# A change to a kernel

A Trainium2 kernel in raw Bass. Each change is traced through the code before it is run; then its result is given, and at the end why.

## The inputs

The reference program's inputs, by name, type and shape:

~~~text
x: float32 [8, 256, 512]
ctx_2048: float32 [8, 256, 512]
L0_attn_Wq: float32 [512, 2048]
L0_attn_Wk: float32 [512, 512]
L0_attn_Wv: float32 [512, 512]
L0_attn_Wo: float32 [2048, 512]
L0_attn_bo: float32 [512]
L0_xattn_ssm_kernel: float32 [32, 512]
L0_xattn_D: float32 [32]
L0_ffn_w_gate_up: float32 [4096, 512]
L0_ffn_w_proj: float32 [512, 2048]
~~~

## The kernel

This version passes the check below. Parts that the changes do not touch are left out, as marked.

~~~python
from contextlib import ExitStack
import concourse.bass as bass
import numpy as np
from concourse import mybir
F32 = mybir.dt.float32
F16 = mybir.dt.float16
BF16 = mybir.dt.bfloat16
I32 = mybir.dt.int32
ALU = mybir.AluOpType
ACT = mybir.ActivationFunctionType
AX_X = mybir.AxisListType.X
AX_XY = mybir.AxisListType.XY
ABSMAX = bass.bass_isa.ReduceOp.absmax
P = 128
B, S, D = 8, 256, 512
TT = S // P
DB = D // P
NH, NG, DH = 32, 8, 64
REP = NH // NG
QT, KT = NH // 2, NG // 2
KV = NG * DH
CB = NH * DH // P
CAUSAL = S + P
HM, HD = 32, 8
ND = HD // 2 + 1
WRAP = HD + ND - 1
LB = D // P
HID = 4 * D
HB = HID // P
GROUP = 64
AHEAD = 4
WQT = (2 * HID * D + D * HID) // (P * 512) // B
GUT = 2 * HID // P // B
LN_EPS = 1e-5
RMS_EPS = float(np.finfo(np.float32).eps)
ACT_SCALE = 2.0 ** 8
W_TOP = 2.0 ** 13
V_DOWN = 2.0 ** -17
SQ = 32
Q_PIECES, O_PIECES = 4, 8
CAP = 30.0
SLOPES = [float(np.float32(2.0) ** np.float32(-(h + 1) * 8.0 / NH)) for h in range(NH)]
def decoder_layer(nc, x, ctx_pairs, wq, wk, wv, wo, bo, kern, dcoef, w_gu, w_p, rope_cos, rope_sin, dist, ident, head_rows, out):
    x2_d = nc.dram_tensor("x2_scratch", (B * S, D), F32).ap()
    kpad_d = nc.dram_tensor("kernel_padded", (HM, P + D), F32).ap()
    guq_d = nc.dram_tensor("gate_up_ternary", (2 * HID, D), BF16).ap()
    pq_d = nc.dram_tensor("proj_ternary", (D, HID), BF16).ap()
# ... lines 48 to 54 left out
    with ExitStack() as stack:
        def sem(name):
            return stack.enter_context(nc.semaphore(name))
        def sb_in(where):
            return lambda name, shape, dt=F32: where.enter_context(nc.sbuf_tensor(name, shape, dt))
        sb = sb_in(stack)
        bank = stack.enter_context(nc.psum_tensor("bank", [P, 8, 512], F32))
# ... lines 62 to 67 left out
        with ExitStack() as p1:
# ... lines 69 to 71 left out
            hT_hi = sb1("hT_hi", [P, DB, S], F16)
            hT_lo = sb1("hT_lo", [P, DB, S], F16)
            xin = sb1("xin", [P, TT, D])
            wo_raw = sb1("wo_raw", [P, 2, CB // O_PIECES, D])
            ctx_hi = sb1("ctx_hi", [P, CB, S], F16)
            ctx_lo = sb1("ctx_lo", [P, CB, S], F16)
            xres = sb1("xres", [P, TT, D])
            region_o = sb1("region_o", [P, CB * D])
            qT1 = sb1("qT1", [P, QT, S])
            kz = sb1("kz", [P, KT, 2, S])
            v1 = sb1("v1", [P, TT, NG, P])
            parts = sb1("parts", [P, 2, 2, 2, S])
            region_c = sb1("region_c", [P, 3 * REP * CAUSAL])
            cos_s = sb1("cos_s", [P, S])
            sin_s = sb1("sin_s", [P, S])
            dist_s = sb1("dist_s", [P, CAUSAL])
            bo_s = sb1("bo_s", [P, D])
            head_rows_s = sb1("head_rows_s", [P, 2])
            rsum = sb1("rsum", [P, 2 * S])
            rsumT = sb1("rsumT", [P, 2 * S])
            rinv = sb1("rinv", [P, 2 * S // SQ])
# ... lines 93 to 96 left out
            wpow = sb1("wpow", [P, 4])
            winv = sb1("winv", [P, 4])
            wscale = sb1("wscale", [P, 4])
            undo_k = sb1("undo_k", [P, 2])
            undo_qk = sb1("undo_qk", [P, 2])
            undo_o = sb1("undo_o", [P, 1])
            dcol = sb1("dcol", [HM, 1])
            gsum = sb1("gsum", [P, WQT, 512 // GROUP])
# ... lines 105 to 147 left out
        sc = region_c[:].rearrange("p (n h c) -> p n h c", n=3, h=REP)
        kpad = w_bf[0:HM].rearrange("p t n -> p (t n)").bitcast(F32)[:, 0:P + D]
        wffn_parts = wffn[:].rearrange("p t n -> p (t n)").bitcast(BF16).rearrange("p (v t n) -> p v t n", v=2, t=WQT)
        w_by, w_ternary = wffn_parts[:, 0], wffn_parts[:, 1]
        I_K, I_V, I_Q, I_O = range(4)
        q_cols = [slice(c * (NH * DH // Q_PIECES), (c + 1) * (NH * DH // Q_PIECES)) for c in range(Q_PIECES)]
        o_rows = [slice(c * (CB // O_PIECES), (c + 1) * (CB // O_PIECES)) for c in range(O_PIECES)]
        k_cols, v_cols = slice(NH * DH, NH * DH + KV), slice(NH * DH + KV, NH * DH + 2 * KV)
        W_PIECES = {
# ... lines 157 to 161 left out
        FIRST = {I_K: 0, I_V: 1, I_Q: 2, I_O: 2 + Q_PIECES}
        consts_in = sem("consts_in")
        ident_in = sem("ident_in")
        rope_in = sem("rope_in")
# ... lines 166 to 171 left out
        wpiece_done = sem("wpiece_done")
        wmax_done = sem("wmax_done")
        wtop_done = sem("wtop_done")
        wscale_step = sem("wscale_step")
# ... lines 176 to 178 left out
        wo_lo_done = sem("wo_lo_done")
        undo_done = sem("undo_done")
# ... lines 181 to 187 left out
        t_filled = sem("t_filled")
# ... lines 189 to 192 left out
        q_filled = sem("q_filled")
        k_parts = sem("k_parts")
        k_summed = sem("k_summed")
        k_ready = sem("k_ready")
        v_ready = sem("v_ready")
        q_parts = sem("q_parts")
        q_ready = sem("q_ready")
        sc_filled = sem("sc_filled")
        biased = sem("biased")
        tanh_done = sem("tanh_done")
# ... lines 203 to 252 left out
        down_filled = sem("down_filled")
        y_done = sem("y_done")
        out_stored = sem("out_stored")
        N_ROPE, N_CONST = 3, 2
        QUANT_STORES = 16 * (1 + WQT - GUT)
        STEPS = NG + 2
        PREP_AT, TURN_AT = 0, 1
        WO_SCALED = O_PIECES // 2
        OUT_AT, TURN3_AT = 1, 4
        QUANT_STEPS = 11
        THRESHOLDS, DIGITS = 4, 8
        TURN = 512
        GU_TURNS = 2 * HID // TURN
        TURNS = GU_TURNS + HID // TURN
        K_BANK = 4
        def pv_bank(g):
            return 0 if g in (1, 3, 5) else 2 if g == NG - 1 else 6
        passed = sem("passed")
        def wait_apart(eng, signal, value):
            eng.wait_ge(signal, value)
            eng.sem_inc(passed, 1)
        block = stack.enter_context(nc.Block())
        @block.sync
        def _(sp):
            def load_x(b):
                sp.dma_start(xin[:], x_t[b]).then_inc(xin_in, 16)
            def load_residual(b):
                sp.dma_start(xres[:], x_t[b]).then_inc(xres_in, 16)
            def load_ffn(b):
                sp.dma_start(wffn[:, 0:GUT, :], gu_t[b]).then_inc(wffn_in, 16)
                sp.dma_start(wffn[:, GUT:WQT, :].rearrange("p a (c d) -> p (a c) d", d=S), p_t[b]).then_inc(wffn_in, 16)
            def store_ffn(b):
                sp.wait_ge(quant_step, QUANT_STEPS * (b + 1))
                sp.dma_start(guq_t[b], w_ternary[:, 0:GUT, :]).then_inc(quant_stored, 16)
                for t in range(WQT - GUT):
                    sp.dma_start(pq_t[b, :, 2 * t:2 * t + 2, :],
                                 w_ternary[:, GUT + t, :].rearrange("p (c d) -> p c d", d=S)).then_inc(quant_stored, 16)
            def store_x2(b):
                sp.wait_ge(x2_ready, TT * (b + 1))
                sp.dma_start(x2_t[b], xres[:]).then_inc(x2_stored, 16)
            def load_piece(n, dst, src):
                sp.dma_start(dst, src).then_inc(w_in[n], 16)
# ... lines 295 to 297 left out
            load_piece(FIRST[I_V], wv_raw, wv.rearrange("(k p) n -> p k n", p=P))
            sp.dma_start(cos_s[:], rope_cos).then_inc(rope_in, 16)
            sp.dma_start(sin_s[:], rope_sin).then_inc(rope_in, 16)
            sp.dma_start(head_rows_s[:], head_rows).then_inc(rope_in, 16)
            for c in range(Q_PIECES):
                load_piece(FIRST[I_Q] + c, wq_raw[:, :, q_cols[c]], wq.rearrange("(k p) n -> p k n", p=P)[:, :, q_cols[c]])
            sp.dma_start(dist_s[:], dist).then_inc(consts_in, 16)
# ... lines 305 to 307 left out
            def load_wo(c):
                sp.dma_start(wo_raw[:, c % 2], wo.rearrange("(k p) n -> p k n", p=P)[:, o_rows[c], :]).then_inc(wo_in[c % 2], 16)
            load_wo(0)
            load_wo(1)
            sp.wait_ge(t_filled, TT)
            load_x(1)
            sp.wait_ge(kpad_step, 2)
            sp.dma_start(kpad_d, kpad).then_inc(kpad_stored, 16)
            sp.wait_ge(kpad_stored, 16)
            for c in range(2, O_PIECES + 2):
                sp.wait_ge(wpiece_done, Q_PIECES + c - 1)
                load_wo(c % O_PIECES)
            load_residual(0)
            load_ffn(0)
            for c in range(2, O_PIECES):
                sp.wait_ge(wo_lo_done, c - 1)
                load_wo(c)
            def load_head(h, p):
                src = bass.AP(kpad_d.tensor, h * (P + D) + 1, [[1, P], [1, D]])
                sp.dma_start(toep[:, p, :], src).then_inc(toep_in[p], 16)
                sp.dma_start(cpair[:, p], ctx_pairs[h]).then_inc(toep_in[p], 16)
            def turn_over(b):
                store_x2(b - 1)
                sp.wait_ge(x2_stored, 16 * b)
                load_residual(b)
                store_ffn(b - 1)
                sp.wait_ge(quant_stored, QUANT_STORES * b)
                load_ffn(b)
            with sp.Fori(1, B - 1) as b:
                sp.wait_ge(t_filled, TT * (b + 1))
                load_x(b + 1)
                turn_over(b)
            def load_x2(tiles):
                rows = x2_d[tiles.start * P:tiles.stop * P]
                sp.dma_start(x2r[:, tiles, :], rows.rearrange("(n p) d -> p n d", p=P)).then_inc(x2r_in, 16)
            sp.wait_ge(v_filled, TT * B)
# ... lines 344 to 361 left out
        def _(pe):
# ... lines 363 to 402 left out
                    mm.then_inc(v_filled, 1)
            def scores(b, g, first):
                if g == 0:
                    pe.wait_ge(k_ready, 2 * (b + 1))
                if g % 2 == 0:
                    pe.wait_ge(q_ready, NG * b + g + 2)
                if g:
                    pe.wait_ge(biased, NG * b + g)
                elif not first:
                    pe.wait_ge(pv_free, (NG + 1) * b)
                for h in range(REP):
                    q = qT1[:, REP * (g // 2) + h, :]
                    pe.matmul(bank[:, 2 + h, 0:S], kz[:, g // 2, g % 2, 0:P], q, start=True, stop=True)
                    mm = pe.matmul(bank[:, 2 + h, S:CAUSAL], kz[:, g // 2, g % 2, P:S], q[:, P:S], start=True, stop=True)
                    mm.then_inc(sc_filled, 1)
            def values(b, g, last):
                pe.wait_ge(masked, NG * b + g + 1)
# ... lines 420 to 443 left out
            def attend(b, first=False, last=False):
                for step in range(STEPS):
                    if step < NG:
                        scores(b, step, first)
                    if step < TT and not first:
                        output(b - 1, step)
                    if step >= 2:
                        values(b, step - 2, last)
                    if step == NG and not last:
                        project_keys(b + 1)
                    if step == NG + 1 and not last:
                        project_queries(b + 1, range(0, 2))
                    if step == TURN_AT and not last:
                        for i in range(TT):
                            turn(b + 1, i)
                if not last:
                    project_queries(b + 1, range(2, NG))
                    project_values(b + 1)
# ... lines 462 to 572 left out
        def _(act):
            def high(b, i):
                act.wait_ge(t_filled, TT * b + i + 1)
                act.activation(hT_hi[:, :, i * P:(i + 1) * P], bank[:, i, :].rearrange("p (k s) -> p k s", k=DB),
                               ACT.Copy, scale=ACT_SCALE).then_inc(hT_hi_done, 1)
            def project(b, at=0):
                for i in range(TT):
                    act.wait_ge(v_filled, TT * b + i + 1)
                    act.activation(v1[:, i, :, 0:DH], bank[:, at + i, :].rearrange("p (g c) -> p g c", g=NG),
                                   ACT.Copy, scale=V_DOWN).then_inc(v_ready, 1)
            def high_weight(n, c):
                raw, hi, _ = W_PIECES[n][c]
                act.wait_ge(wscale_step, 4 * (n + 1))
                if n == I_O:
                    act.wait_ge(wo_in[c % 2], 16 * (O_PIECES // 2 + c // 2 + 1))
                    act.activation(raw, raw, ACT.Copy, scale=wscale[:, n:n + 1]).then_inc(wo_scaled, 1)
                    act.wait_ge(wo_scaled, c + 1)
                    act.copy(hi, raw).then_inc(w_hi_done, 1)
                else:
                    act.activation(hi, raw, ACT.Copy, scale=wscale[:, n:n + 1]).then_inc(w_hi_done, 1)
            def take_sums(b, g, first):
                for o in range(2):
                    act.wait_ge(pv_filled, 2 * (NG * b + g) + o + 1)
                    if o == 0 and (g or not first):
                        act.wait_ge(rsum_turned, NG * b + g)
                    last = act.copy(rsum[o * DH:(o + 1) * DH], bank[DH:P, pv_bank(g) + o, :])
                last.then_inc(sums_copied, 1)
            def high_ctx(b, g):
                act.wait_ge(pv_free, (NG + 1) * b + g + 2)
                act.activation(ctx_hi[:, 2 * g:2 * g + 2, :], ctx32[:, g % 2], ACT.Copy).then_inc(ctx_hi_done, 1)
            def round_share(f):
                act.wait_ge(wffn_in, 32 * (f + 1))
                act.copy(w_bf[:], wffn[:]).then_inc(w_rounded, 1)
            def spread(f, what, step):
# ... lines 607 to 609 left out
            def attend(b, first=False, last=False):
                for step in range(STEPS):
                    if step == 0 and not first:
                        round_share(b - 1)
                    if step == 1 and not first:
                        spread(b - 1, gscale, DIGITS)
                    if step >= 3:
                        take_sums(b, step - 3, first)
                    if step < NG:
                        s = sc[:, step % 3].rearrange("p h c -> p (h c)")
                        act.wait_ge(biased, NG * b + step + 1)
                        act.activation(s, s, ACT.Tanh, scale=1.0 / (DH ** 0.5 * CAP)).then_inc(tanh_done, 1)
                        act.wait_ge(tanh_done, NG * b + step + 1)
                        act.activation(s, s, ACT.Exp, scale=CAP).then_inc(exp_done, 1)
                    if step == 0 and not first:
                        spread(b - 1, gthr, THRESHOLDS)
                    if first and WO_SCALED < step <= WO_SCALED + O_PIECES // 2:
                        for c in range(2):
                            high_weight(I_O, 2 * (step - WO_SCALED - 1) + c)
                    if step >= 4:
                        high_ctx(b, step - 4)
                    if step == TURN_AT and not last:
                        for i in range(TT):
                            high(b + 1, i)
                take_sums(b, NG - 1, first)
                high_ctx(b, NG - 2)
                high_ctx(b, NG - 1)
                if not last:
                    project(b + 1)
            high_weight(I_K, 0)
            for i in range(TT):
# ... lines 641 to 643 left out
            project(0, at=2)
            for c in range(Q_PIECES):
                high_weight(I_Q, c)
            act.wait_ge(w_lo_done, FIRST[I_O])
            attend(0, first=True)
            with act.Fori(1, B - 1) as b:
                attend(b)
# ... lines 651 to 716 left out
        def _(dve):
# ... lines 718 to 724 left out
            def prepare(b):
                dve.wait_ge(xin_in, 16 * (b + 1))
                for i in range(TT):
                    statistics(xin[:, i, :], i, TT * b + i)
            def prepared(b):
                for i in range(TT):
                    standardise(xin[:, i, :], xin[:, i, :], i, b, ln_done)
# ... lines 732 to 736 left out
            def rotate(n, u, cos, sin, parts_done):
                src = bank[:, u, :].rearrange("p (t s) -> p t s", t=2)
                def table(t, rows):
                    return t[rows].unsqueeze(1).to_broadcast([rows.stop - rows.start, 2, S])
                dve.tensor_tensor(parts[:, n, 0], src, table(cos, slice(0, P)), ALU.mult)
                lower, upper = slice(0, DH), slice(DH, P)
                dve.tensor_tensor(parts[lower, n, 1], src[upper], table(sin, upper), ALU.mult)
                dve.tensor_tensor(parts[upper, n, 1], src[lower], table(sin, lower), ALU.mult).then_inc(parts_done, 1)
            def rotate_keys(b, first=False):
                if not first:
                    dve.wait_ge(q_ready, NG * b)
                for u in range(2):
                    dve.wait_ge(k_filled, 2 * b + u + 1)
                    rotate(u, K_BANK + u, cos_s, sin_s, k_parts)
            def sum_keys(b):
                for u in range(2):
                    dve.wait_ge(k_parts, 2 * b + u + 1)
                    dve.tensor_tensor(parts[:, u, 0], parts[:, u, 0], parts[:, u, 1], ALU.add).then_inc(k_summed, 1)
                for u in range(2):
                    dve.wait_ge(k_summed, 2 * b + u + 1)
                    for v in range(2):
                        last = dve.tensor_scalar(kz[:, 2 * u:2 * u + 2, v, :], parts[:, u, 0], undo_qk[:, v:v + 1], None, ALU.mult)
                    last.then_inc(k_ready, 1)
            def rotate_queries(b, units):
                for u in units:
                    dve.wait_ge(q_filled, NG * b + u + 1)
                    if u < 2:
                        dve.wait_ge(k_ready, 2 * b + u + 1)
                    else:
                        dve.wait_ge(q_ready, NG * b + u - 1)
                    rotate(u % 2, u % 2, cos_s, sin_s, q_parts)
            def bias(b, g):
                for h in range(REP):
                    dve.wait_ge(sc_filled, REP * (NG * b + g) + h + 1)
                    last = dve.scalar_tensor_tensor(sc[:, g % 3, h, :], dist_s[:], SLOPES[REP * g + h],
                                                    bank[:, 2 + h, 0:CAUSAL], ALU.mult, ALU.add)
                last.then_inc(biased, 1)
# ... lines 774 to 802 left out
            def largest_of_piece(n, c):
                if n == I_O:
                    dve.wait_ge(wo_in[c % 2], 16 * (c // 2 + 1))
                else:
                    dve.wait_ge(w_in[FIRST[n] + c], 16)
                raw = W_PIECES[n][c][0]
                if len(W_PIECES[n]) == 1:
                    dve.tensor_reduce(wmax[:, n:n + 1], raw, AX_XY, ALU.max, apply_absolute_value=True).then_inc(wmax_done, 1)
                else:
                    dve.tensor_reduce(wmax_piece[:, FIRST[n] - 2 + c:FIRST[n] - 1 + c], raw, AX_XY, ALU.max,
                                      apply_absolute_value=True).then_inc(wpiece_done, 1)
            def largest_of_pieces(n):
                first, end = FIRST[n] - 2, FIRST[n] - 2 + len(W_PIECES[n])
                dve.wait_ge(wpiece_done, end)
                dve.tensor_reduce(wmax[:, n:n + 1], wmax_piece[:, first:end], AX_X, ALU.max).then_inc(wmax_done, 1)
            def find_scale(n):
                dve.wait_ge(wtop_done, n + 1)
                one = slice(n, n + 1)
                dve.tensor_scalar(wpow[:, one].bitcast(I32), wtop[:, one].bitcast(I32), 0x7F800000, None,
                                  ALU.bitwise_and).then_inc(wscale_step, 1)
                dve.wait_ge(wscale_step, 4 * n + 1)
                dve.tensor_scalar(wpow[:, one], wpow[:, one], 2.0 ** -100, 2.0 ** 100, ALU.max, ALU.min).then_inc(wscale_step, 1)
                dve.wait_ge(wscale_step, 4 * n + 2)
                dve.reciprocal(winv[:, one], wpow[:, one]).then_inc(wscale_step, 1)
                dve.wait_ge(wscale_step, 4 * n + 3)
                dve.tensor_scalar(wscale[:, one], winv[:, one], W_TOP, None, ALU.mult).then_inc(wscale_step, 1)
            def low_weight(n, c):
                raw, hi, lo = W_PIECES[n][c]
                dve.wait_ge(w_hi_done, FIRST[n] + c + 1)
                dve.scalar_tensor_tensor(lo, raw, wscale[:, n:n + 1], hi, ALU.mult, ALU.subtract).then_inc(w_lo_done, 1)
# ... lines 833 to 842 left out
            def statistics2(n):
                step = 2 * B * TT + 2 * n
                dve.bn_stats(ln2_stats[:, n, :], x2r[:, n, :]).then_inc(ln_step, 1)
                dve.wait_ge(ln_step, step + 1)
                dve.bn_aggr(ln2_mv[:, n, :], ln2_stats[:, n, :]).then_inc(ln_step, 1)
# ... lines 848 to 877 left out
            def attend(b, first=False, last=False):
                for step in range(STEPS):
                    if step < NG:
                        bias(b, step)
                    if step == PREP_AT and not last:
                        prepare(b + 1)
                    if step == PREP_AT + 1 and not last:
                        prepared(b + 1)
                    if step == TURN_AT + 1 and not last:
                        for i in range(TT):
                            low(b + 1, i)
                    if step == 0 and not first:
                        find_thresholds(b - 1)
                        find_digits(b - 1)
                    if step == 1 and not first:
                        scale_digits(b - 1)
                    if step < TT and not first:
                        output(b - 1, step)
                    if step >= 3:
                        normalise(b, step - 3, first)
                    if step == NG and not last:
                        rotate_keys(b + 1)
                    if step == NG + 1 and not last:
                        sum_keys(b + 1)
                        rotate_queries(b + 1, range(0, 2))
                    if last and step >= STEPS - B + 1:
                        if step == STEPS - B + 1:
                            dve.wait_ge(x2r_in, 16)
                        if step == STEPS - 1:
                            dve.wait_ge(x2r_in, 32)
                        for n in range(TT):
                            statistics2(TT * (step - STEPS + B - 1) + n)
                    if first:
                        weigh_wo(step)
                normalise(b, NG - 1, first)
                if not last:
                    rotate_queries(b + 1, range(2, NG))
            def undo_scale(dst, src, n):
                dve.tensor_scalar(dst[:], src[:], wpow[:, n:n + 1], 1.0 / (ACT_SCALE * W_TOP), ALU.mult, ALU.mult).then_inc(undo_done, 1)
            prepare(0)
            largest_of_piece(I_K, 0)
            prepared(0)
# ... lines 920 to 924 left out
            find_scale(I_V)
            low_weight(I_V, 0)
            dve.wait_ge(rope_in, 16 * N_ROPE)
            undo_scale(undo_k, head_rows_s, I_K)
            for c in range(Q_PIECES):
                largest_of_piece(I_Q, c)
            largest_of_pieces(I_Q)
            rotate_keys(0, first=True)
            find_scale(I_Q)
            dve.wait_ge(undo_done, 1)
            undo_scale(undo_qk, undo_k, I_Q)
            dve.wait_ge(undo_done, 2)
            dve.memset(kpad[:, 0:P], 0.0).then_inc(kpad_step, 1)
            low_weight(I_Q, 0)
            sum_keys(0)
            for c in range(1, Q_PIECES):
                low_weight(I_Q, c)
                rotate_queries(0, range(2 * c - 2, 2 * c))
            rotate_queries(0, range(NG - 2, NG))
            dve.wait_ge(kern_in, 32)
            dve.tensor_tensor(kpad[:, P:P + 1], kpad[:, P:P + 1], dcol[:], ALU.add).then_inc(kpad_step, 1)
            dve.wait_ge(consts_in, 16 * N_CONST)
            dve.wait_ge(w_lo_done, FIRST[I_Q])
            dve.sem_inc(pv_free, 1)
            attend(0, first=True)
            with dve.Fori(1, B - 1) as b:
# ... lines 951 to 1071 left out
        def _(pool):
            def deviation(n, steps=None, mv=ln_mv, var=ln_var, rstd=ln_rstd, tiles=slice(0, TT)):
                wait_apart(pool, ln_step, 2 * TT * (n + 1) if steps is None else steps)
                v, r = var[:, tiles], rstd[:, tiles]
                pool.tensor_scalar(v, mv[:, tiles, 1], LN_EPS, None, ALU.add).then_inc(var_done, 1)
                pool.wait_ge(var_done, n + 1)
                pool.tensor_tensor(r, v, exponent[:].to_broadcast([P, tiles.stop - tiles.start]), ALU.pow).then_inc(rstd_done, 1)
            def deviation3(b):
                deviation(B + 2 + b, 2 * TT * (2 * B + b + 1))
            def add_parts(b, units):
                for u in units:
                    pool.wait_ge(q_parts, NG * b + u + 1)
                    pool.tensor_tensor(qT1[:, 2 * u:2 * u + 2, :], parts[:, u % 2, 0], parts[:, u % 2, 1], ALU.add).then_inc(q_ready, 1)
            def mask(b, g):
                wait_apart(pool, exp_done, NG * b + g + 1)
                s = sc[:, g % 3]
                for col in (0, S):
                    last = pool.affine_select(s[:, :, col:col + P], s[:, :, col:col + P], pattern=[[0, REP], [1, P]],
                                              compare_op=ALU.is_ge, fill=0.0, base=0, channel_multiplier=-1)
                last.then_inc(masked, 1)
            def low_ctx(b, g):
                pool.wait_ge(ctx_hi_done, NG * b + g + 1)
                pool.tensor_tensor(ctx_lo[:, 2 * g:2 * g + 2, :], ctx32[:, g % 2], ctx_hi[:, 2 * g:2 * g + 2, :],
                                   ALU.subtract).then_inc(ctx_lo_done, 1)
            def largest(n):
                pool.wait_ge(wmax_done, n + 1)
                pool.partition_all_reduce(wtop[:, n:n + 1], wmax[:, n:n + 1], P, ABSMAX).then_inc(wtop_done, 1)
            def attend(b, first=False, last=False):
                for step in range(STEPS):
                    if step < NG:
                        mask(b, step)
                    if step == PREP_AT and not last:
                        deviation(b + 1)
                    if step == WO_SCALED - 1 and first:
                        largest(I_O)
                    if first and WO_SCALED < step <= WO_SCALED + O_PIECES // 2:
                        for c in range(2 * (step - WO_SCALED - 1), 2 * (step - WO_SCALED)):
                            raw, hi, lo = W_PIECES[I_O][c]
                            pool.wait_ge(w_hi_done, FIRST[I_O] + c + 1)
                            pool.tensor_tensor(lo, raw, hi, ALU.subtract).then_inc(wo_lo_done, 1)
                    if step == NG + 1 and not last:
                        add_parts(b + 1, range(0, 2))
                    if step >= 4:
                        low_ctx(b, step - 4)
                for n in range(2):
                    low_ctx(b, NG - 2 + n)
                    if not last:
                        add_parts(b + 1, range(n + 2, n + 3))
                if not last:
                    add_parts(b + 1, range(4, NG))
            pool.memset(exponent[:], -0.5).then_inc(fills, 1)
            pool.memset(v1[:, :, :, DH:P], 1.0).then_inc(fills, 1)
            pool.wait_ge(fills, 1)
            deviation(0)
            for n in (I_K, I_V, I_Q):
                largest(n)
            add_parts(0, range(NG))
            attend(0, first=True)
            with pool.Fori(1, B - 1) as b:
                attend(b)
# ... lines 1132 to 1180 left out
def shape_constants():
    inv_freq = (1.0 / np.float32(10000.0) ** (np.arange(0, DH, 2, dtype=np.float32) / np.float32(DH))).astype(np.float32)
    freqs = inv_freq[:, None] * np.arange(S, dtype=np.float32)[None, :]
    cos = np.tile(np.cos(freqs).astype(np.float32), (4, 1))
    sin = np.tile(np.sin(freqs).astype(np.float32), (4, 1))
    sin[P // 2:] *= -1.0
    t, s = np.arange(P)[:, None], np.arange(S)[None, :]
    dist = np.concatenate([-np.abs(s - t), -np.abs(s[:, P:] - t - P)], axis=1).astype(np.float32)
    second = np.arange(P) // (DH // 2) % 2
    rows = np.stack([1 - second, second], axis=1).astype(np.float32)
    return cos, sin, dist, np.eye(P, dtype=np.float32), rows
def kernel(x, ctx_2048, L0_attn_Wq, L0_attn_Wk, L0_attn_Wv, L0_attn_Wo, L0_attn_bo, L0_xattn_ssm_kernel, L0_xattn_D,
           L0_ffn_w_gate_up, L0_ffn_w_proj):
    import concourse.bacc as bacc
    from concourse.bass_utils import run_bass_kernel_spmd
    def by_tiles(w, heads):
        w = np.asarray(w)
        return w.reshape(D, KT, 2, heads, DH // 2, 2).transpose(0, 1, 3, 5, 2, 4).reshape(D, -1)
    c = np.asarray(ctx_2048).reshape(B, HM, HD, LB, P).transpose(1, 4, 3, 0, 2)[:, ::-1]
    c = np.concatenate([c, c[..., 0:WRAP - HD]], axis=-1).reshape(HM, P, LB * B, WRAP)
    cos, sin, dist, ident, rows = shape_constants()
    arrays = {
        "x": x, "ctx_pairs": c, "wq": by_tiles(L0_attn_Wq, REP), "wk": by_tiles(L0_attn_Wk, 1), "wv": L0_attn_Wv, "wo": L0_attn_Wo,
        "bo": L0_attn_bo, "kern": L0_xattn_ssm_kernel, "dcoef": L0_xattn_D, "w_gu": L0_ffn_w_gate_up, "w_p": L0_ffn_w_proj,
        "rope_cos": cos, "rope_sin": sin, "dist": dist, "ident": ident, "head_rows": rows,
    }
    arrays = {n: np.ascontiguousarray(a) for n, a in arrays.items()}
    nc = bacc.Bacc("TRN2", target_bir_lowering=False, num_devices=1)
    aps = [nc.dram_tensor(n, a.shape, mybir.dt.from_np(a.dtype), kind="ExternalInput").ap() for n, a in arrays.items()]
    out = nc.dram_tensor("out", (B, S, D), F32, kind="ExternalOutput").ap()
    decoder_layer(nc, *aps, out)
    r = run_bass_kernel_spmd(nc, [arrays], core_ids=[0])
    return r.results[0]["out"]
~~~

## The check

Each version is built for the chip and then run in the instruction-level simulator with its race detector on. The run must end, and the outputs must be finite and agree with the reference within bounds. A version can fail by a data race, a semaphore race, a deadlock, NaN or inf, wrong values, a read of memory that it has not written, or a refusal by the build. The simulator fills memory that was never written with NaN and refuses most reads of bytes that still belong to an earlier tile.

## Change 1, to the kernel above

~~~diff
--- before.py
+++ after.py
@@ -35,12 +35,14 @@
 RMS_EPS = float(np.finfo(np.float32).eps)
 ACT_SCALE = 2.0 ** 8
 W_TOP = 2.0 ** 13
+QK_DOWN = 2.0 ** -16
 V_DOWN = 2.0 ** -17
 SQ = 32
 Q_PIECES, O_PIECES = 4, 8
+RING = 3
 CAP = 30.0
 SLOPES = [float(np.float32(2.0) ** np.float32(-(h + 1) * 8.0 / NH)) for h in range(NH)]
-def decoder_layer(nc, x, ctx_pairs, wq, wk, wv, wo, bo, kern, dcoef, w_gu, w_p, rope_cos, rope_sin, dist, ident, head_rows, out):
+def decoder_layer(nc, x, ctx_pairs, wq, wk, wv, wo, bo, kern, dcoef, w_gu, w_p, rope_cos, rope_sin, dist, ident, out):
     x2_d = nc.dram_tensor("x2_scratch", (B * S, D), F32).ap()
     kpad_d = nc.dram_tensor("kernel_padded", (HM, P + D), F32).ap()
     guq_d = nc.dram_tensor("gate_up_ternary", (2 * HID, D), BF16).ap()
@@ -72,21 +74,20 @@
             hT_hi = sb1("hT_hi", [P, DB, S], F16)
             hT_lo = sb1("hT_lo", [P, DB, S], F16)
             xin = sb1("xin", [P, TT, D])
-            wo_raw = sb1("wo_raw", [P, 2, CB // O_PIECES, D])
+            parts = sb1("parts", [P, RING, 2, 2, S])
+            q_lo = sb1("q_lo", [P, 2, 2, S], F16)
             ctx_hi = sb1("ctx_hi", [P, CB, S], F16)
             ctx_lo = sb1("ctx_lo", [P, CB, S], F16)
             xres = sb1("xres", [P, TT, D])
             region_o = sb1("region_o", [P, CB * D])
-            qT1 = sb1("qT1", [P, QT, S])
-            kz = sb1("kz", [P, KT, 2, S])
+            q_s = sb1("q_s", [P, 2, QT, S], F16)
+            k_s = sb1("k_s", [P, 2, 2, KT, S], F16)
             v1 = sb1("v1", [P, TT, NG, P])
-            parts = sb1("parts", [P, 2, 2, 2, S])
             region_c = sb1("region_c", [P, 3 * REP * CAUSAL])
             cos_s = sb1("cos_s", [P, S])
             sin_s = sb1("sin_s", [P, S])
             dist_s = sb1("dist_s", [P, CAUSAL])
             bo_s = sb1("bo_s", [P, D])
-            head_rows_s = sb1("head_rows_s", [P, 2])
             rsum = sb1("rsum", [P, 2 * S])
             rsumT = sb1("rsumT", [P, 2 * S])
             rinv = sb1("rinv", [P, 2 * S // SQ])
@@ -97,8 +98,8 @@
             wpow = sb1("wpow", [P, 4])
             winv = sb1("winv", [P, 4])
             wscale = sb1("wscale", [P, 4])
-            undo_k = sb1("undo_k", [P, 2])
-            undo_qk = sb1("undo_qk", [P, 2])
+            cap_scale = sb1("cap_scale", [P, 1])
+            dist_scale = sb1("dist_scale", [P, 1])
             undo_o = sb1("undo_o", [P, 1])
             dcol = sb1("dcol", [HM, 1])
             gsum = sb1("gsum", [P, WQT, 512 // GROUP])
@@ -148,6 +149,7 @@
         sc = region_c[:].rearrange("p (n h c) -> p n h c", n=3, h=REP)
         kpad = w_bf[0:HM].rearrange("p t n -> p (t n)").bitcast(F32)[:, 0:P + D]
         wffn_parts = wffn[:].rearrange("p t n -> p (t n)").bitcast(BF16).rearrange("p (v t n) -> p v t n", v=2, t=WQT)
+        wo_raw = wffn[:, 0:4].rearrange("p (v c) n -> p v c n", v=2)
         w_by, w_ternary = wffn_parts[:, 0], wffn_parts[:, 1]
         I_K, I_V, I_Q, I_O = range(4)
         q_cols = [slice(c * (NH * DH // Q_PIECES), (c + 1) * (NH * DH // Q_PIECES)) for c in range(Q_PIECES)]
@@ -193,10 +195,15 @@
         q_filled = sem("q_filled")
         k_parts = sem("k_parts")
         k_summed = sem("k_summed")
-        k_ready = sem("k_ready")
+        k_hi_done = sem("k_hi_done")
+        k_lo_done = sem("k_lo_done")
+        k_in = sem("k_in")
         v_ready = sem("v_ready")
         q_parts = sem("q_parts")
-        q_ready = sem("q_ready")
+        q_summed = sem("q_summed")
+        q_hi_done = sem("q_hi_done")
+        q_lo_done = sem("q_lo_done")
+        q_in = [sem(f"q_in{u}") for u in range(NG)]
         sc_filled = sem("sc_filled")
         biased = sem("biased")
         tanh_done = sem("tanh_done")
@@ -253,12 +260,13 @@
         down_filled = sem("down_filled")
         y_done = sem("y_done")
         out_stored = sem("out_stored")
-        N_ROPE, N_CONST = 3, 2
+        N_ROPE, N_CONST = 2, 2
         QUANT_STORES = 16 * (1 + WQT - GUT)
         STEPS = NG + 2
         PREP_AT, TURN_AT = 0, 1
         WO_SCALED = O_PIECES // 2
         OUT_AT, TURN3_AT = 1, 4
+        PLACED_K, PLACED_Q = 16 * 8, 16 * 4
         QUANT_STEPS = 11
         THRESHOLDS, DIGITS = 4, 8
         TURN = 512
@@ -298,7 +306,6 @@
             load_piece(FIRST[I_V], wv_raw, wv.rearrange("(k p) n -> p k n", p=P))
             sp.dma_start(cos_s[:], rope_cos).then_inc(rope_in, 16)
             sp.dma_start(sin_s[:], rope_sin).then_inc(rope_in, 16)
-            sp.dma_start(head_rows_s[:], head_rows).then_inc(rope_in, 16)
             for c in range(Q_PIECES):
                 load_piece(FIRST[I_Q] + c, wq_raw[:, :, q_cols[c]], wq.rearrange("(k p) n -> p k n", p=P)[:, :, q_cols[c]])
             sp.dma_start(dist_s[:], dist).then_inc(consts_in, 16)
@@ -311,17 +318,38 @@
             load_wo(1)
             sp.wait_ge(t_filled, TT)
             load_x(1)
+            def place(dst, src, v, done):
+                for rows in (0, P // 2):
+                    to, at = rows + (1 - v) * DH // 2, rows + v * DH // 2
+                    sp.dma_start(dst[to:to + DH // 2], src[at:at + DH // 2]).then_inc(done, 16)
+            def place_parts(b):
+                sp.wait_ge(k_lo_done, 2 * (b + 1))
+                for part in range(2):
+                    for v in range(2):
+                        k = k_s[:, part, v].rearrange("p t s -> p (t s)")
+                        place(k, k, v, k_in)
+                for u in range(NG):
+                    sp.wait_ge(q_lo_done, NG * b + u + 1)
+                    low_part = q_lo[:, u % 2].rearrange("p t s -> p (t s)")
+                    for v in range(2):
+                        q = q_s[:, v, 2 * u:2 * u + 2].rearrange("p t s -> p (t s)")
+                        place(q, low_part, v, q_in[u])
+            place_parts(0)
+            for c in range(2, O_PIECES + 2):
+                sp.wait_ge(wpiece_done, Q_PIECES + c - 1)
+                load_wo(c % O_PIECES)
             sp.wait_ge(kpad_step, 2)
             sp.dma_start(kpad_d, kpad).then_inc(kpad_stored, 16)
             sp.wait_ge(kpad_stored, 16)
-            for c in range(2, O_PIECES + 2):
-                sp.wait_ge(wpiece_done, Q_PIECES + c - 1)
-                load_wo(c % O_PIECES)
             load_residual(0)
-            load_ffn(0)
+            sp.wait_ge(t_filled, 2 * TT)
+            load_x(2)
             for c in range(2, O_PIECES):
                 sp.wait_ge(wo_lo_done, c - 1)
                 load_wo(c)
+            sp.wait_ge(wo_lo_done, O_PIECES)
+            load_ffn(0)
+            place_parts(1)
             def load_head(h, p):
                 src = bass.AP(kpad_d.tensor, h * (P + D) + 1, [[1, P], [1, D]])
                 sp.dma_start(toep[:, p, :], src).then_inc(toep_in[p], 16)
@@ -333,10 +361,13 @@
                 store_ffn(b - 1)
                 sp.wait_ge(quant_stored, QUANT_STORES * b)
                 load_ffn(b)
-            with sp.Fori(1, B - 1) as b:
-                sp.wait_ge(t_filled, TT * (b + 1))
-                load_x(b + 1)
+            with sp.Fori(1, B - 2) as b:
                 turn_over(b)
+                sp.wait_ge(t_filled, TT * (b + 2))
+                load_x(b + 2)
+                place_parts(b + 1)
+            turn_over(B - 2)
+            place_parts(B - 1)
             def load_x2(tiles):
                 rows = x2_d[tiles.start * P:tiles.stop * P]
                 sp.dma_start(x2r[:, tiles, :], rows.rearrange("(n p) d -> p n d", p=P)).then_inc(x2r_in, 16)
@@ -403,17 +434,21 @@
                     mm.then_inc(v_filled, 1)
             def scores(b, g, first):
                 if g == 0:
-                    pe.wait_ge(k_ready, 2 * (b + 1))
+                    pe.wait_ge(k_in, PLACED_K * (b + 1))
                 if g % 2 == 0:
-                    pe.wait_ge(q_ready, NG * b + g + 2)
+                    for u in (g, g + 1):
+                        pe.wait_ge(q_in[u], PLACED_Q * (b + 1))
                 if g:
                     pe.wait_ge(biased, NG * b + g)
                 elif not first:
                     pe.wait_ge(pv_free, (NG + 1) * b)
                 for h in range(REP):
-                    q = qT1[:, REP * (g // 2) + h, :]
-                    pe.matmul(bank[:, 2 + h, 0:S], kz[:, g // 2, g % 2, 0:P], q, start=True, stop=True)
-                    mm = pe.matmul(bank[:, 2 + h, S:CAUSAL], kz[:, g // 2, g % 2, P:S], q[:, P:S], start=True, stop=True)
+                    q = q_s[:, g % 2, REP * (g // 2) + h, :]
+                    high, low = (k_s[:, part, g % 2, g // 2, :] for part in range(2))
+                    pe.matmul(bank[:, 2 + h, 0:S], high[:, 0:P], q, start=True, stop=False)
+                    pe.matmul(bank[:, 2 + h, 0:S], low[:, 0:P], q, start=False, stop=True)
+                    pe.matmul(bank[:, 2 + h, S:CAUSAL], high[:, P:S], q[:, P:S], start=True, stop=False)
+                    mm = pe.matmul(bank[:, 2 + h, S:CAUSAL], low[:, P:S], q[:, P:S], start=False, stop=True)
                     mm.then_inc(sc_filled, 1)
             def values(b, g, last):
                 pe.wait_ge(masked, NG * b + g + 1)
@@ -600,6 +635,18 @@
             def high_ctx(b, g):
                 act.wait_ge(pv_free, (NG + 1) * b + g + 2)
                 act.activation(ctx_hi[:, 2 * g:2 * g + 2, :], ctx32[:, g % 2], ACT.Copy).then_inc(ctx_hi_done, 1)
+            def high_keys(b):
+                for u in range(2):
+                    act.wait_ge(k_summed, 2 * b + u + 1)
+                    for v in range(2):
+                        last = act.copy(k_s[:, 0, v, 2 * u:2 * u + 2, :], parts[:, u, 0])
+                    last.then_inc(k_hi_done, 1)
+            def high_queries(b, units):
+                for u in units:
+                    act.wait_ge(q_summed, NG * b + u + 1)
+                    for v in range(2):
+                        last = act.copy(q_s[:, v, 2 * u:2 * u + 2, :], parts[:, (u + 2) % RING, 0])
+                    last.then_inc(q_hi_done, 1)
             def round_share(f):
                 act.wait_ge(wffn_in, 32 * (f + 1))
                 act.copy(w_bf[:], wffn[:]).then_inc(w_rounded, 1)
@@ -618,7 +665,7 @@
                     if step < NG:
                         s = sc[:, step % 3].rearrange("p h c -> p (h c)")
                         act.wait_ge(biased, NG * b + step + 1)
-                        act.activation(s, s, ACT.Tanh, scale=1.0 / (DH ** 0.5 * CAP)).then_inc(tanh_done, 1)
+                        act.activation(s, s, ACT.Tanh, scale=cap_scale[:]).then_inc(tanh_done, 1)
                         act.wait_ge(tanh_done, NG * b + step + 1)
                         act.activation(s, s, ACT.Exp, scale=CAP).then_inc(exp_done, 1)
                     if step == 0 and not first:
@@ -631,9 +678,17 @@
                     if step == TURN_AT and not last:
                         for i in range(TT):
                             high(b + 1, i)
+                if not last:
+                    high_keys(b + 1)
                 take_sums(b, NG - 1, first)
+                if not last:
+                    high_queries(b + 1, range(0, 1))
                 high_ctx(b, NG - 2)
+                if not last:
+                    high_queries(b + 1, range(1, 2))
                 high_ctx(b, NG - 1)
+                if not last:
+                    high_queries(b + 1, range(2, NG))
                 if not last:
                     project(b + 1)
             high_weight(I_K, 0)
@@ -644,6 +699,9 @@
             project(0, at=2)
             for c in range(Q_PIECES):
                 high_weight(I_Q, c)
+                if c == 1:
+                    high_keys(0)
+            high_queries(0, range(NG))
             act.wait_ge(w_lo_done, FIRST[I_O])
             attend(0, first=True)
             with act.Fori(1, B - 1) as b:
@@ -744,7 +802,7 @@
                 dve.tensor_tensor(parts[upper, n, 1], src[lower], table(sin, lower), ALU.mult).then_inc(parts_done, 1)
             def rotate_keys(b, first=False):
                 if not first:
-                    dve.wait_ge(q_ready, NG * b)
+                    dve.wait_ge(q_lo_done, NG * b)
                 for u in range(2):
                     dve.wait_ge(k_filled, 2 * b + u + 1)
                     rotate(u, K_BANK + u, cos_s, sin_s, k_parts)
@@ -752,19 +810,20 @@
                 for u in range(2):
                     dve.wait_ge(k_parts, 2 * b + u + 1)
                     dve.tensor_tensor(parts[:, u, 0], parts[:, u, 0], parts[:, u, 1], ALU.add).then_inc(k_summed, 1)
-                for u in range(2):
-                    dve.wait_ge(k_summed, 2 * b + u + 1)
-                    for v in range(2):
-                        last = dve.tensor_scalar(kz[:, 2 * u:2 * u + 2, v, :], parts[:, u, 0], undo_qk[:, v:v + 1], None, ALU.mult)
-                    last.then_inc(k_ready, 1)
+            def low_keys(b, u):
+                dve.wait_ge(k_hi_done, 2 * b + u + 1)
+                for v in range(2):
+                    last = dve.tensor_tensor(k_s[:, 1, v, 2 * u:2 * u + 2, :], parts[:, u, 0], k_s[:, 0, v, 2 * u:2 * u + 2, :],
+                                             ALU.subtract)
+                last.then_inc(k_lo_done, 1)
             def rotate_queries(b, units):
                 for u in units:
                     dve.wait_ge(q_filled, NG * b + u + 1)
-                    if u < 2:
-                        dve.wait_ge(k_ready, 2 * b + u + 1)
-                    else:
-                        dve.wait_ge(q_ready, NG * b + u - 1)
-                    rotate(u % 2, u % 2, cos_s, sin_s, q_parts)
+                    if u in (1, 2):
+                        dve.wait_ge(k_lo_done, 2 * b + u)
+                    if u >= RING:
+                        dve.wait_ge(q_lo_done, NG * b + u - RING + 1)
+                    rotate((u + 2) % RING, u % 2, cos_s, sin_s, q_parts)
             def bias(b, g):
                 for h in range(REP):
                     dve.wait_ge(sc_filled, REP * (NG * b + g) + h + 1)
@@ -821,7 +880,7 @@
                 dve.tensor_scalar(wpow[:, one].bitcast(I32), wtop[:, one].bitcast(I32), 0x7F800000, None,
                                   ALU.bitwise_and).then_inc(wscale_step, 1)
                 dve.wait_ge(wscale_step, 4 * n + 1)
-                dve.tensor_scalar(wpow[:, one], wpow[:, one], 2.0 ** -100, 2.0 ** 100, ALU.max, ALU.min).then_inc(wscale_step, 1)
+                dve.tensor_scalar(wpow[:, one], wpow[:, one], 2.0 ** -50, 2.0 ** 100, ALU.max, ALU.min).then_inc(wscale_step, 1)
                 dve.wait_ge(wscale_step, 4 * n + 2)
                 dve.reciprocal(winv[:, one], wpow[:, one]).then_inc(wscale_step, 1)
                 dve.wait_ge(wscale_step, 4 * n + 3)
@@ -899,7 +958,7 @@
                         rotate_keys(b + 1)
                     if step == NG + 1 and not last:
                         sum_keys(b + 1)
-                        rotate_queries(b + 1, range(0, 2))
+                        rotate_queries(b + 1, range(0, 1))
                     if last and step >= STEPS - B + 1:
                         if step == STEPS - B + 1:
                             dve.wait_ge(x2r_in, 16)
@@ -909,11 +968,13 @@
                             statistics2(TT * (step - STEPS + B - 1) + n)
                     if first:
                         weigh_wo(step)
+                if not last:
+                    for u in range(2):
+                        low_keys(b + 1, u)
+                    rotate_queries(b + 1, range(1, 2))
                 normalise(b, NG - 1, first)
                 if not last:
                     rotate_queries(b + 1, range(2, NG))
-            def undo_scale(dst, src, n):
-                dve.tensor_scalar(dst[:], src[:], wpow[:, n:n + 1], 1.0 / (ACT_SCALE * W_TOP), ALU.mult, ALU.mult).then_inc(undo_done, 1)
             prepare(0)
             largest_of_piece(I_K, 0)
             prepared(0)
@@ -925,25 +986,34 @@
             find_scale(I_V)
             low_weight(I_V, 0)
             dve.wait_ge(rope_in, 16 * N_ROPE)
-            undo_scale(undo_k, head_rows_s, I_K)
             for c in range(Q_PIECES):
                 largest_of_piece(I_Q, c)
             largest_of_pieces(I_Q)
             rotate_keys(0, first=True)
             find_scale(I_Q)
-            dve.wait_ge(undo_done, 1)
-            undo_scale(undo_qk, undo_k, I_Q)
-            dve.wait_ge(undo_done, 2)
+            by = 1.0 / (QK_DOWN * ACT_SCALE * W_TOP) ** 2
+            dve.tensor_scalar(cap_scale[:], wpow[:, I_K:I_K + 1], wpow[:, I_Q:I_Q + 1], by / (DH ** 0.5 * CAP),
+                              ALU.mult, ALU.mult)
+            dve.tensor_scalar(dist_scale[:], winv[:, I_K:I_K + 1], winv[:, I_Q:I_Q + 1], 1.0 / by, ALU.mult, ALU.mult
+                              ).then_inc(undo_done, 1)
             dve.memset(kpad[:, 0:P], 0.0).then_inc(kpad_step, 1)
             low_weight(I_Q, 0)
             sum_keys(0)
-            for c in range(1, Q_PIECES):
+            low_weight(I_Q, 1)
+            rotate_queries(0, range(0, 1))
+            for u in range(2):
+                low_keys(0, u)
+            rotate_queries(0, range(1, 2))
+            for c in range(2, Q_PIECES):
                 low_weight(I_Q, c)
                 rotate_queries(0, range(2 * c - 2, 2 * c))
             rotate_queries(0, range(NG - 2, NG))
             dve.wait_ge(kern_in, 32)
             dve.tensor_tensor(kpad[:, P:P + 1], kpad[:, P:P + 1], dcol[:], ALU.add).then_inc(kpad_step, 1)
             dve.wait_ge(consts_in, 16 * N_CONST)
+            dve.wait_ge(undo_done, 1)
+            dve.tensor_scalar(dist_s[:], dist_s[:], dist_scale[:], None, ALU.mult).then_inc(undo_done, 1)
+            dve.wait_ge(undo_done, 2)
             dve.wait_ge(w_lo_done, FIRST[I_Q])
             dve.sem_inc(pv_free, 1)
             attend(0, first=True)
@@ -1078,10 +1148,18 @@
                 pool.tensor_tensor(r, v, exponent[:].to_broadcast([P, tiles.stop - tiles.start]), ALU.pow).then_inc(rstd_done, 1)
             def deviation3(b):
                 deviation(B + 2 + b, 2 * TT * (2 * B + b + 1))
-            def add_parts(b, units):
-                for u in units:
-                    pool.wait_ge(q_parts, NG * b + u + 1)
-                    pool.tensor_tensor(qT1[:, 2 * u:2 * u + 2, :], parts[:, u % 2, 0], parts[:, u % 2, 1], ALU.add).then_inc(q_ready, 1)
+            def add_parts(b, u):
+                n = (u + 2) % RING
+                pool.wait_ge(q_parts, NG * b + u + 1)
+                pool.tensor_tensor(parts[:, n, 0], parts[:, n, 0], parts[:, n, 1], ALU.add).then_inc(q_summed, 1)
+            def low_queries(b, u, first=False):
+                pool.wait_ge(q_hi_done, NG * b + u + 1)
+                if u >= 2:
+                    pool.wait_ge(q_in[u - 2], PLACED_Q * (b + 1))
+                elif not first:
+                    pool.wait_ge(q_in[NG - 2 + u], PLACED_Q * b)
+                pool.tensor_tensor(q_lo[:, u % 2], parts[:, (u + 2) % RING, 0], q_s[:, 0, 2 * u:2 * u + 2, :],
+                                   ALU.subtract).then_inc(q_lo_done, 1)
             def mask(b, g):
                 wait_apart(pool, exp_done, NG * b + g + 1)
                 s = sc[:, g % 3]
@@ -1110,22 +1188,29 @@
                             pool.wait_ge(w_hi_done, FIRST[I_O] + c + 1)
                             pool.tensor_tensor(lo, raw, hi, ALU.subtract).then_inc(wo_lo_done, 1)
                     if step == NG + 1 and not last:
-                        add_parts(b + 1, range(0, 2))
+                        add_parts(b + 1, 0)
                     if step >= 4:
                         low_ctx(b, step - 4)
-                for n in range(2):
-                    low_ctx(b, NG - 2 + n)
+                for u in range(NG):
+                    if u < 2:
+                        low_ctx(b, NG - 2 + u)
                     if not last:
-                        add_parts(b + 1, range(n + 2, n + 3))
+                        if u:
+                            add_parts(b + 1, u)
+                            low_queries(b + 1, u - 1)
                 if not last:
-                    add_parts(b + 1, range(4, NG))
+                    low_queries(b + 1, NG - 1)
             pool.memset(exponent[:], -0.5).then_inc(fills, 1)
             pool.memset(v1[:, :, :, DH:P], 1.0).then_inc(fills, 1)
             pool.wait_ge(fills, 1)
             deviation(0)
             for n in (I_K, I_V, I_Q):
                 largest(n)
-            add_parts(0, range(NG))
+            for u in range(NG):
+                add_parts(0, u)
+                if u:
+                    low_queries(0, u - 1, first=True)
+            low_queries(0, NG - 1)
             attend(0, first=True)
             with pool.Fori(1, B - 1) as b:
                 attend(b)
@@ -1181,14 +1266,12 @@
 def shape_constants():
     inv_freq = (1.0 / np.float32(10000.0) ** (np.arange(0, DH, 2, dtype=np.float32) / np.float32(DH))).astype(np.float32)
     freqs = inv_freq[:, None] * np.arange(S, dtype=np.float32)[None, :]
-    cos = np.tile(np.cos(freqs).astype(np.float32), (4, 1))
-    sin = np.tile(np.sin(freqs).astype(np.float32), (4, 1))
+    cos = np.tile(np.cos(freqs).astype(np.float32), (4, 1)) * np.float32(QK_DOWN)
+    sin = np.tile(np.sin(freqs).astype(np.float32), (4, 1)) * np.float32(QK_DOWN)
     sin[P // 2:] *= -1.0
     t, s = np.arange(P)[:, None], np.arange(S)[None, :]
     dist = np.concatenate([-np.abs(s - t), -np.abs(s[:, P:] - t - P)], axis=1).astype(np.float32)
-    second = np.arange(P) // (DH // 2) % 2
-    rows = np.stack([1 - second, second], axis=1).astype(np.float32)
-    return cos, sin, dist, np.eye(P, dtype=np.float32), rows
+    return cos, sin, dist, np.eye(P, dtype=np.float32)
 def kernel(x, ctx_2048, L0_attn_Wq, L0_attn_Wk, L0_attn_Wv, L0_attn_Wo, L0_attn_bo, L0_xattn_ssm_kernel, L0_xattn_D,
            L0_ffn_w_gate_up, L0_ffn_w_proj):
     import concourse.bacc as bacc
@@ -1198,11 +1281,11 @@
         return w.reshape(D, KT, 2, heads, DH // 2, 2).transpose(0, 1, 3, 5, 2, 4).reshape(D, -1)
     c = np.asarray(ctx_2048).reshape(B, HM, HD, LB, P).transpose(1, 4, 3, 0, 2)[:, ::-1]
     c = np.concatenate([c, c[..., 0:WRAP - HD]], axis=-1).reshape(HM, P, LB * B, WRAP)
-    cos, sin, dist, ident, rows = shape_constants()
+    cos, sin, dist, ident = shape_constants()
     arrays = {
         "x": x, "ctx_pairs": c, "wq": by_tiles(L0_attn_Wq, REP), "wk": by_tiles(L0_attn_Wk, 1), "wv": L0_attn_Wv, "wo": L0_attn_Wo,
         "bo": L0_attn_bo, "kern": L0_xattn_ssm_kernel, "dcoef": L0_xattn_D, "w_gu": L0_ffn_w_gate_up, "w_p": L0_ffn_w_proj,
-        "rope_cos": cos, "rope_sin": sin, "dist": dist, "ident": ident, "head_rows": rows,
+        "rope_cos": cos, "rope_sin": sin, "dist": dist, "ident": ident,
     }
     arrays = {n: np.ascontiguousarray(a) for n, a in arrays.items()}
     nc = bacc.Bacc("TRN2", target_bir_lowering=False, num_devices=1)
~~~

### Trace

1. Hunks in order.
 - Constants: `QK_DOWN`, `RING = 3`; `head_rows` leaves the signature.
 - SBUF: `wo_raw`, `qT1`, `kz`, old `parts` go; `parts` [P,3,2,2,S], `q_lo`, `q_s`, `k_s`, `cap_scale`, `dist_scale` come. `wo_raw` becomes a view of `wffn[:, 0:4]`.
 - Semaphores: `k_ready` and `q_ready` go; `k_hi_done`, `k_lo_done`, `k_in`, `q_summed`, `q_hi_done`, `q_lo_done`, `q_in[0..7]` come.
 - SP: `place`/`place_parts`, reordered loads, loop bounds.
 - PE: `scores` has four fp16 matmuls per head into banks 2..5.
 - ACT: `high_keys`, `high_queries`, a pointer scale on Tanh.
 - DVE: `low_keys`, ring slots in `rotate_queries`, scales, reordered prelude.
 - Pool: `add_parts(b, u)`, `low_queries`, a new tail loop.
 - Host: cos and sin times `QK_DOWN`, `rows` removed.

2. Space. Removed per partition: 8 + 16 + 8 + 8 = 40 KiB. Added: `parts` 12, `q_lo` 2, `q_s` 16, `k_s` 8 = 38 KiB. The total shrinks, so no sum is needed. The second phase's placement over these bytes is in left-out lines.

3. `wo_raw` view. WQT = 6, so `wffn[:, 0:4]` has 4 x 512 elements and the view is [P,2,2,512], the old shape. Can `load_ffn(0)` overwrite a live Wo piece? SP first does `sp.wait_ge(wo_lo_done, O_PIECES)`, the count of Pool's eight subtractions, each of which follows ACT's `w_hi_done`. That holds.

4. Layout of `place`. `by_tiles` puts rows as parity, kv head, 32 lanes. For v=0, `to` is 32 and `at` is 0, then 96 and 64. After placement `k_s[:, part, v]` holds head v in both halves, and `q_s[:, v]` holds q_hi in head v's rows and q_lo in the others. The product is (k_hi + k_lo)(q_hi + q_lo). Counts: 2·2·2 = 8 DMAs match `PLACED_K = 16 * 8`; 2·2 = 4 match `PLACED_Q`. Both waits take the full total, as the Trainium skill's DMA page requires (only the full 16 per DMA says that data landed).

5. PSUM groups. In one bank, columns 0:S are finished with `start=True` then `start=False` before columns S:CAUSAL start. The second `start=True` clears the bank's bits but not the data, per the Trainium skill's PSUM page, and the first group receives no further matmul. Nothing is lost.

6. Scales. `by` = 1/(2^-16·2^8·2^13)^2 = 2^-10; `cap_scale` undoes both weight scales and `dist_scale` applies them to `dist_s`. `wpow` and `winv` were waited on at `wscale_step` 4n+3 inside `find_scale(I_Q)`. `dist_s` is scaled after `undo_done` 1, and DVE waits for 2 before its first `bias`. Users of `undo_o` are partly left out (`weigh_wo`).

7. Ring slots. Queries use (u+2)%3: u=0→2, 1→0, 2→1, 3→2, 7→0. u=1 and u=2 overwrite key slots after `k_lo_done` 2b+1 and 2b+2. u≥3 waits for `q_lo_done` NG*b+u-2, which is query u-3. `rotate_keys` waits for NG*b. Each reuse has its wait.

8. Prelude order. DVE issues rotate 0, `low_keys`, rotate 1, then pieces 2 and 3. ACT issues high weights 0 and 1, `high_keys(0)`, weights 2 and 3, `high_queries(0, range(NG))`. Pool issues add 0, add 1, low 0, add 2, low 1. Rotate 3 needs `q_lo_done` 1, which needs add 1 (rotate 1) and `q_hi_done` 1. Rotate 4 needs low 1, behind add 2 (rotate 2). Pool's low 2 needs `q_in[0]`, and SP places it after `q_lo_done` 1. The prelude finishes.

9. SP order in attend(0). First-pass Wo loads wait on `wpiece_done`; `t_filled` 2·TT comes from the turn at step 1, whose `xin` was loaded by `load_x(1)`. Neither needs a later SP instruction by the printed lines. The loop b=1..5 loads x 3..7 and places 2..6; the two lines after it cover `turn_over(6)` and `place_parts(7)`.

10. Tail of attend(b) when not last. Question: do the new ACT and Pool orders agree? Take b=0, NG=8.
 ACT, after the step loop, whose `high_ctx` calls ran g=0..5 (`ctx_hi_done` = 6): `high_keys(1)`; `take_sums(0,7)`; `high_queries(1, range(0,1))`, which waits for `q_summed` 9; `high_ctx(0,6)`, giving `ctx_hi_done` 7; `high_queries(1, range(1,2))`, which waits for `q_summed` 10; `high_ctx(0,7)`, giving `ctx_hi_done` 8.
 Pool, at step 9: `add_parts(1,0)`, giving `q_summed` 9, then `low_ctx(0,5)`. Then `for u in range(NG)`. At u=0: `low_ctx(0,6)`, which waits for `ctx_hi_done` 7. At u=1: `low_ctx(b, NG - 2 + u)` is `low_ctx(0,7)`, which waits for `NG * b + g + 1` = 8, and only afterwards `add_parts(b + 1, u)`, which would give `q_summed` 10.

11. Up to `high_ctx(0,6)` the two queues feed each other: 9 arrives from step 9, and 7 arrives before Pool's u=1. Next ACT stands at `act.wait_ge(q_summed, NG * b + u + 1)` with value 8·1+1+1 = 10. Pool stands at `pool.wait_ge(ctx_hi_done, ...)` with value 8.

12. Could another increment release either? `q_summed` is incremented in the printed code only by `add_parts`, one per unit; 8 in the prelude plus 1 at step 9 gives 9. `ctx_hi_done` is incremented only by `high_ctx`, once per g; seven have run. Could an engine pass its own wait? The Trainium skill's PSUM page calls ScalarE's and GpSimd's queues strict FIFO, so `high_ctx(0,7)` stays behind the ACT wait and `add_parts(1,1)` behind the Pool wait. The cycle is closed: ACT needs Pool's add of unit 1, Pool needs ACT's high part of group 7.

13. The old tail had no such cycle. ACT called `high_ctx(b, NG-2)` and `high_ctx(b, NG-1)` with no query wait between them. The new `high_queries(b + 1, range(1, 2))` between the two is what joins the queues. In attend(0) the `if not last` condition holds, so it is met in the first batch.

14. Other places. Pool's `low_queries` reuse of `q_lo` waits on `q_in[u-2]` or on the previous batch's `q_in[NG-2+u]`. `k_s` and `q_s` are rewritten only after ACT has passed `biased` for all eight groups, so PE has finished reading them. `k_in` and `q_in` of the next batch cannot start before PE's waits of this one, for the same reason.

15. Weighing. No data race, illegal operand or unwritten read was found in the printed lines before the tail of attend(0). The ACT/Pool cycle there depends on no timing and is met on every schedule. The forecast is that the run stops at the end of the first attention batch, with ACT waiting on `q_summed` 10 and Pool on `ctx_hi_done` 8.

Verdict before the run: it deadlocks (chance of passing: 3 in 100).

### Result

The version deadlocked.

~~~text
DeadlockException: Deadlock detected!
simulate(): machine quiescent with 57 timeline(s) still parked — deadlock:
  core 0 I-1204: parked on SemWait { wait: SyncWait { sync_type: semaphore, id: 143, ant_name: Some("q_parts"), wait_mode: sem_ge_imm, wait_value: Some(12), wait_reg: None }, receive_overhead_ns: 29 }
  core 0 I-1221: parked on DeviceA
~~~

## Trying a fix

Steps 10 to 12 found it. The printed `q_parts` wait for 12 is Pool's later `add_parts(1, 3)`, behind the closed cycle; the message is cut before `q_summed` 10 or `ctx_hi_done` 8. Adding unit 1 before `low_ctx(0, 7)` matches ACT's order.

~~~diff
--- before.py
+++ after.py
@@ -1193,10 +1193,10 @@
                         low_ctx(b, step - 4)
                 for u in range(NG):
+                    if u and not last:
+                        add_parts(b + 1, u)
                     if u < 2:
                         low_ctx(b, NG - 2 + u)
-                    if not last:
-                        if u:
-                            add_parts(b + 1, u)
-                            low_queries(b + 1, u - 1)
+                    if u and not last:
+                        low_queries(b + 1, u - 1)
                 if not last:
                     low_queries(b + 1, NG - 1)
~~~

Pool now raises `q_summed` to 10 before it waits for `ctx_hi_done` 8. Its new earlier wait, `q_parts` 10, comes from DVE's rotation of unit 1, which precedes `normalise(0, 7)`, so ACT can then run `high_ctx(0, 7)`. Counts and space stay the same. A second fault may have been hidden in later batches, in the left-out bank waits or buffer placement, or in the fp16 values; the printed waits show none. Chance of passing: 83 in 100.

The patched version passed the check.

The run confirms that the kernel passes once Pool adds unit 1 before `low_ctx(0, 7)`; the patched version was not run on a chip. The message names no engine, so the `q_parts` wait for 12 need not be Pool's, as the try said: PE's left-out lines may hold such a wait too. On either engine it stands behind the cycle: the count of 12 needs DVE's `rotate_queries` of unit 3, which waits for `q_lo_done` 9, and Pool raises that only after `low_ctx(0, 7)`. The patch cures the fault. It gives up starting the last `low_ctx` ahead of that add. Moving ACT's `high_ctx(b, NG - 1)` ahead of `high_queries(b + 1, range(1, 2))` would also break the cycle.

## Why change 1 failed

Two in-order queues that feed each other need an order in which every increment comes before the wait that depends on it. The rule comes from program order within ACT and within Pool. Before the change, ACT's tail had no wait on Pool's query adds before either of its last two `high_ctx` calls, so neither `low_ctx` call could close a cycle with a query add. A chip would hang too, since these waits cannot be satisfied.

The trace in hindsight. The forecast was right. Steps 10 to 12 decided it, and their counts of nine adds and seven high parts hold when recounted.

Step 15 named the two waits at the head of the cycle, whereas the message prints a `q_parts` wait that depends on the cycle; the pair itself is not printed.

Step 6 touched `weigh_wo`, which is partly left out, and did not rest on it. No second fault showed. The pass of the patched version settles, for the simulator, the doubts on Wo staging, bank groups, scales, ring slots and `place` in steps 3 to 9, and on buffer reuse in step 14.

To carry over. Where a change adds work to the tails of two in-order engines that feed each other, write both queues side by side with their semaphore values, and check that no wait stands ahead of the increment which the other engine needs before it can satisfy that wait.
